# A change to a kernel

A Trainium2 kernel in raw Bass. Each change is traced through the code before it is run; then its result is given, and at the end why.

## The kernel

This version passes the check below. Parts that the changes do not touch are left out, as marked.

~~~python
from contextlib import ExitStack
import numpy as np
import concourse.bass as bass
import concourse.mybir as mybir
from concourse.alu_op_type import AluOpType as ALU
F32 = mybir.dt.float32
I32 = mybir.dt.int32
U32 = mybir.dt.uint32
ACT = mybir.ActivationFunctionType
AX = mybir.AxisListType
P = 128
B = 8
T = 256
# ... lines 14 to 16 left out
NC = D // P
N = 16
R = 64
RX = R + 1 + 2 * N
TAPS = 4
LR = 16
LRG = 32
GR = P // LRG
SLOTS = 32
E = 8
ER = 64
EK = E * ER // P
EG = E * ER
GX = EG // 2 + E
Q = 4
NQ = N // Q
QT = NQ * T
CHUNKS = B * NC
LAST = B - 1
LEAD = 20
# ... lines 37 to 43 stand in the diff
def u_chunks(i):
    b, c = split(i)
    if b == 0:
        if c == 0:
            return []
        if c <= 4:
            return [NC + 2 * (c - 1), NC + 2 * c - 1]
        if c <= 10:
            return [NC + 8 + (c - 5)]
        if c == 11:
            return [NC + 14, NC + 15]
    return [i + LEAD] if i + LEAD < CHUNKS else []
def part_job(i):
    b, c = split(i)
    return ((c - 8) // 4, (c - 8) % 4) if b == LAST and c >= 8 else None
def late_job(i):
    b, c = split(i)
    if b == 0:
        return {13: ("b2", 0, 0), 14: ("g", 0, 5), 15: ("g", 0, 6)}.get(c)
    f, j = b - 1, b + 2
# ... lines 64 to 73 left out
    if c == 11:
        return ("cond", j, 6) if j < B else None
    return {12: ("wb", f, 0), 13: ("A", f, 1), 14: ("wb", f, 1), 15: ("B", f, 0)}[c]
def small_job(i):
# ... lines 78 to 87 left out
    if c == 9 and j < B:
        return ("cond", j, 4)
    if c in (10, 11):
        return (("lg", "wT")[c - 10], f, 0)
# ... lines 92 to 94 left out
def half_job(i):
    b, c = split(i)
    if b == 0:
        if c == 2:
            return ("la", 2, 0)
        return ("cond", 2, c - 3) if 3 <= c <= 10 else None
# ... lines 101 to 103 left out
    if f == 0 and c == 1:
        return ("la", 3, 0)
    if j < B and c in (3, 5, 7, 8, 9, 11):
        return ("cond", j, {3: 0, 5: 1, 7: 2, 8: 3, 9: 5, 11: 7}[c])
    if c == 14 and b + 3 < B:
        return ("la", b + 3, 0)
# ... lines 110 to 115 left out
def small_turn(i):
    kind = small_job(i)[0] if small_job(i) else None
    return {"ms": 0, "wT": 2}.get(kind, 1)
def slot_jobs(i):
    return [j for j in (late_job(i), small_job(i), half_job(i), end_job(i)) if j]
LATE_JOBS = [("la", 1, 0), ("ms", 0, 0), ("dt", 0, 0)] + [late_job(i) for i in range(CHUNKS) if late_job(i)]
HALF_JOBS = [half_job(i) for i in range(CHUNKS) if half_job(i)]
SMALL_JOBS = [("la", 0, 0), ("xp", 0, 0), ("dt", 0, 1)]
for _i in range(CHUNKS):
# ... lines 125 to 132 left out
def job_tiles(job):
    kind, b, k = job
    if kind == "cond":
        return [("cond", b, k)]
# ... lines 137 to 149 left out
def slot_tiles(i):
    tiles = []
    for job in (late_job(i), small_job(i), half_job(i)):
        if job:
            tiles += job_tiles(job)
    if i == 0:
        tiles += [("cond", 1, m) for m in range(3, KH)]
    tiles += [("u", v, 0) for v in u_chunks(i)]
    if i + 1 < CHUNKS:
        tiles += [("gate", i + 1, 0)]
    if part_job(i):
        part, k = part_job(i)
        tiles += [("wo1" if part == 0 else "wo2", 2 * k, 0), ("wo1" if part == 0 else "wo2", 2 * k + 1, 0)]
    return tiles
PRO_TILES = [("cond", 0, m) for m in range(KH)] + [("u", v, 0) for v in range(NC)] + [("cond", 1, 0), ("cond", 1, 1),
    ("gate", 0, 0), ("cond", 1, 2)]
TAIL_TILES = [("wo3", m, 0) for m in range(PAIRS)] + [("A", LAST, m) for m in range(EK)] + [
    ("B", LAST, m) for m in range(PAIRS)]
TILES = list(PRO_TILES)
for _i in range(CHUNKS):
    TILES += slot_tiles(_i)
TILES += TAIL_TILES
TILE_NO = {t: n for n, t in enumerate(TILES)}
# ... lines 173 to 179 stand in the diff
        def sem(name):
            return ctx.enter_context(nc.semaphore(name))
        bc_rows = nc.dram_tensor("bc_rows", (B, 2 * N, T), F32, kind="Internal").ap()
        G_tiles = nc.dram_tensor("G_tiles", (EK, P, KH, P), F32, kind="Internal").ap()
        b2g_rows = nc.dram_tensor("b2g_rows", (B, LR, EG + E), F32, kind="Internal").ap()
# ... lines 185 to 191 stand in the diff
        A_sb = sb("A_sb", [P, NC * N])
        D_sb = sb("D_sb", [P, NC])
        cw = sb("cw", [P, NC, TAPS])
        cb = sb("cb", [P, NC])
        lnw = sb("lnw", [RX, 1])
        one64 = sb("one64", [P, 2])
        cond_bias = sb("cond_bias", [P, KH])
        base_bias = sb("base_bias", [P, KH])
        b2_gate = sb("b2_gate", [P, E])
        bias_gate = sb("bias_gate", [P, E])
        eps = sb("eps", [RX, 1])
        wt = sb("wt", [P, W_RING, KH, P])
        cA = sb("cA", [P, KH, LRG])
        cB = sb("cB", [P, H])
        c2A = sb("c2A", [P, KH, LRG])
        b2g = sb("b2g", [P, EG + E])
        xb = sb("xb", [P, KH, T])
        x2_flat = sb("x2", [P, KH * T + 4 * E])
        h0 = sb("h0", [P, 3, KH, T])
        u_sb = sb("u_sb", [P, U_RING, T])
        delta = sb("delta", [P, NC, T])
        yg_flat = sb("yg", [P, Y_RING * T + 4 * E])
        bc = sb("bc", [P, 2, N, T])
        st = sb("st", [P, ST_RING, NQ, T])
        w_sb = sb("w_sb", [P, 2, T])
        up = sb("up", [P, 2, T + TAPS - 1])
        qg = sb("qg", [P, 2, T])
        xs = sb("xs", [RX, T])
        sq = sb("sq", [RX, T])
        nrm = xs
        la = sb("la", [P, T])
        la2 = sb("la2", [P, T])
        hw = sb("hw", [P, EK, T])
        tmp = sb("tmp", [P, 2, 2, T])
        top = sb("top", [P, 2, E])
        tix = sb("tix", [P, 2, E], U32)
# ... lines 228 to 234 stand in the diff
        st_flat = st[:, :, :, :].rearrange("p a n t -> p (a n t)")
        def GTx(k):
            rows, n = (x2_flat, 0) if k < 4 else (yg_flat, NC * T)
            return rows[:, n + k % 4 * (EG + E):n + (k % 4 + 1) * (EG + E)]
        x7 = h0[:, 2, :, :]
        x7_flat = x7.rearrange("p k t -> p (k t)")
        def x_of(f):
            return x7 if f == LAST else x2[:, :, :]
        b2_all = hw_flat.rearrange("p (k b r) -> p k b r", b=B, k=KH)
        g_stage = yg_flat[:, (NC - 2) * T:NC * T]
        b2_stage = hw_flat[:, 0:EG]
        g_stage2 = hw_flat[:, EG:2 * EG]
        wx_all = st_flat[:, 0:NC * RX].rearrange("p (c r) -> p c r", c=NC)
        Tps = [ctx.enter_context(nc.psum_tensor(f"scan{i}", [P, QT], F32)) for i in range(2)]
        late, ubank, gbank, small = [ctx.enter_context(nc.psum_tensor(n, [P, 512], F32))
                                     for n in ("late", "ubank", "gbank", "small")]
        def quarter(r):
            return Tps[r // 2][:, (r % 2) * 512:(r % 2 + 1) * 512]
        def cond_home(j, m):
# ... lines 254 to 262 left out
        def part_home(i, h):
            if i == CHUNKS - 1:
# ... lines 265 to 281 left out
        B_ld = [sem(f"B_ld{i}") for i in range(Q)]
        C_ld = [sem(f"C_ld{i}") for i in range(Q)]
# ... lines 284 to 291 left out
        gate_mm = sem("gate_mm")
        q_done = sem("q_done")
        u_mm = sem("u_mm")
        u_ev = sem("u_ev")
        up_ev = sem("up_ev")
        conv_step = sem("conv_step")
        u_done = sem("u_done")
        late_mm = sem("late_mm")
        late_ev = sem("late_ev")
        small_mm = sem("small_mm")
        small_ev = sem("small_ev")
        half_mm = sem("half_mm")
        half_ev = sem("half_ev")
        act_step = sem("act_step")
        ln_done = sem("ln_done")
        r_done = sem("r_done")
        nrm_done = sem("nrm_done")
        sp_step = sem("sp_step")
        dadd_done = sem("dadd_done")
        dA_done = sem("dA_done")
# ... lines 312 to 320 stand in the diff
        soft = sem("soft")
        ex_done = sem("ex_done")
        wf_done = sem("wf_done")
        part_mm = sem("part_mm")
        part_ev = sem("part_ev")
        x7_ld = sem("x7_ld")
        t_mm = sem("t_mm")
        t_ev = sem("t_ev")
        t_la2 = sem("t_la2")
# ... lines 330 to 336 stand in the diff
                return half_mm, HALF_NO[job] + 1
            return (late_mm, LATE_NO[job] + 1) if job in LATE_NO else (small_mm, SMALL_NO[job] + 1)
        def emptied(job):
            if job in HALF_NO:
                return half_ev, HALF_NO[job] + 1
            return (late_ev, LATE_NO[job] + 1) if job in LATE_NO else (small_ev, SMALL_NO[job] + 1)
        def done_inc(job):
            return half_mm if job in HALF_NO else late_mm if job in LATE_NO else small_mm
        def ev_inc(job):
            return half_ev if job in HALF_NO else late_ev if job in LATE_NO else small_ev
        def home(job):
            return gbank[:, T:2 * T] if job in HALF_NO else late if job in LATE_NO else small
        def read_tile(tile):
            kind, a, k = tile
            if kind == "gate":
                return gate_mm, a + 1
            if kind == "u":
                return u_mm, a + 1
            if kind == "cond" and a < 2:
                return pc_mm, KH * a + k + 1
# ... lines 357 to 366 left out
            return made(JOB_OF[tile])
        def tile_src(tile):
# ... lines 369 to 373 left out
            if kind == "cond":
# ... lines 375 to 396 left out
        def _(sp):
# ... lines 398 to 421 left out
                    sp.dma_start(cB[g * LRG:g * LRG + LR, :], cond_B[bass.ds(rA, 1)].rearrange("a r o -> r (a o)")
                                 ).then_inc(condB_ld, 16)
            def load_cond(j):
                rA = load_factors(j)
                load_x(j)
                load_rows(j, rA)
            def load_ffn(f):
                r2 = sp.value_load(idx_sb[0:1, B + f:B + f + 1], min_val=0, max_val=SLOTS - 1)
                sp.dma_start(c2A[:, :, 0:LR], lora2_A[bass.ds(r2, 1)].rearrange("a p k r -> p (a k) r")).then_inc(ffn_ld, 16)
                for g in range(GR):
                    sp.dma_start(b2g[g * LRG:g * LRG + LR, :], b2g_rows[f]).then_inc(ffn_ld, 16)
            sp.dma_start(idx_sb[:, 0:B], idx_cond).then_inc(idx_ld, 16)
            sp.dma_start(idx_sb[:, B:2 * B], idx_cond2).then_inc(idx_ld, 16)
            load_x(0)
            sp.wait_ge(idx_ld, 32)
            sp.wait_ge(set_cond, 1)
            rA = load_factors(0)
            load_tile(PRO_TILES[0])
            load_rows(0, rA)
            sp.dma_start(cond_bias[:, :], cond_b).then_inc(cbias_ld, 16)
# ... lines 442 to 448 stand in the diff
                sp.dma_start(st_flat[:, h * NC // 2 * RX:(h + 1) * NC // 2 * RX], Wx[h]).then_inc(wx_ld, 16)
            for t in PRO_TILES[6:KH + 4]:
                load_tile(t)
            sp.wait_ge(pc_mm, KH)
            load_cond(1)
            for t in PRO_TILES[KH + 4:]:
                load_tile(t)
            for i in range(CHUNKS):
                b, c = split(i)
                if i == 2:
                    sp.wait_ge(pc_mm, 2 * KH)
                    load_cond(2)
                    sp.dma_start(x2_flat[:, :], GT_all[:, 0:4 * (EG + E)]).then_inc(gt_ld, 16)
                    sp.dma_start(yg_flat[:, NC * T:], GT_all[:, 4 * (EG + E):]).then_inc(gt_ld, 16)
                if i == 7:
                    for f in range(B):
                        r2 = sp.value_load(idx_sb[0:1, B + f:B + f + 1], min_val=0, max_val=SLOTS - 1)
                        sp.dma_start(b2_all[:, :, f:f + 1, :],
                                     lora2_B[bass.ds(r2, 1)].rearrange("a p k r -> p k a r")).then_inc(b2_ld, 16)
                if c == 13 and b + 3 < B:
                    sp.wait_ge(*made(("cond", b + 2, 7)))
# ... lines 470 to 473 left out
                if c == 3 and b > 0:
                    if b == 1:
                        sp.wait_ge(b2g_st, 32)
                        sp.wait_ge(bias_st, 32 * GR)
                        for g in range(GR):
                            row = g * LRG + LR + E
                            sp.dma_start(b2g[row:row + 1, :], bias_rows[g:g + 1, :]).then_inc(brow_ld, 16)
                            sp.dma_start(b2g[g * LRG + LR:g * LRG + LR + E, EG:EG + E], ident_in[0:E, 0:E]).then_inc(brow_ld, 16)
                    else:
                        sp.wait_ge(*made(("A", b - 2, 1)))
# ... lines 484 to 486 left out
            sp.wait_ge(*made(("A", LAST - 1, 1)))
# ... lines 488 to 491 left out
        def _(pe):
            mm = nc.tensor.matmul
            def adapter(job):
                j = job[1]
                pe.wait_ge(cond_ld, 32 * (j + 1))
                for k in range(KH):
                    g = k % GR * LRG
                    last = mm(home(job)[g:g + LRG, 0:T], cA[:, k, :], xb[:, k, :], start=(k < GR), stop=(k >= GR))
                last.then_inc(done_inc(job), 1)
            def cond_chunk(o, j, m):
                n = TILE_NO[("cond", j, m)]
                pe.wait_ge(*loaded(n))
                for k in range(KH):
                    mm(o, wt[:, n % W_RING, k, :], xb[:, k, :], start=(k == 0), stop=False)
                if m == 0:
                    pe.wait_ge(condB_ld, 16 * GR * (j + 1))
                    pe.wait_ge(*emptied(("la", j, 0)))
                return mm(o, cB[:, m * P:(m + 1) * P], la[:, :], start=False, stop=True)
# ... lines 510 to 517 left out
            def u_chunk(v):
# ... lines 519 to 522 left out
                for k in range(KH):
                    last = mm(o[:, 0:T], wt[:, n % W_RING, k, :], h0[:, b % 3, k, :], start=(k == 0), stop=(k == KH - 1))
                last.then_inc(u_mm, 1)
            def h0_ready(b):
                if b < 2:
                    pe.wait_ge(pc_ev, KH * (b + 1))
                elif b == 2:
                    pe.wait_ge(*emptied(("cond", 2, 7)))
                else:
                    for m in (4, 6, 7):
                        pe.wait_ge(*emptied(("cond", b, m)))
# ... lines 534 to 541 left out
            def gate_chunk(i):
# ... lines 543 to 545 left out
                for k in range(KH):
                    last = mm(ubank[:, T:2 * T], wt[:, n % W_RING, k, :], h0[:, b % 3, k, :],
                              start=(k == 0), stop=(k == KH - 1))
                last.then_inc(gate_mm, 1)
            def sum_states(i):
# ... lines 551 to 561 left out
                for k in range(2):
                    last = mm(gbank[:, 0:T], ident[:, :], st[:, n % ST_RING, k, :], start=(k == 0), stop=(k == 1))
                last.then_inc(id_mm, 1)
            def x_proj(job, cs):
                b = job[1]
                pe.wait_ge(u_done, NC * b + cs[-1] + 1)
                for c in cs:
# ... lines 569 to 571 left out
                    last = mm(home(job)[0:RX, 0:T], wx_tile(n)[:, c % 8, :], u_sb[:, (NC * b + c) % U_RING, :],
# ... lines 573 to 575 left out
            def mean_square(job):
                b = job[1]
                pe.wait_ge(act_step, b + 1)
                mm(home(job)[0:RX, 0:T], mean_w[:, :], sq[:, :], start=True, stop=True).then_inc(done_inc(job), 1)
            def dt_proj(job):
                b, j = job[1], job[2]
                pe.wait_ge(nrm_done, b + 1)
                for h in range(2):
                    c = 2 * j + h
                    last = mm(home(job)[:, h * T:(h + 1) * T], wdt[:, c * P:(c + 1) * P], nrm[0:R + 1, :],
                              start=True, stop=True)
                last.then_inc(done_inc(job), 1)
            def w_out(job, o):
                f, m = job[1], job[2]
                for h in range(2):
                    n = TILE_NO[("wout", f, 2 * m + h)]
                    pe.wait_ge(*loaded(n))
                    for k in range(KH):
                        if m == 0 and h == 1 and k == KH - 1:
                            pe.wait_ge(yg_done, NC * (f + 1))
                        last = mm(o, wt[:, n % W_RING, k, :], yg[:, (NC * f + h * KH + k) % Y_RING, :],
                                  start=(h == 0 and k == 0), stop=(h == 1 and k == KH - 1))
                return last
            def out_part(part, k, i):
                pe.wait_ge(yg_done, i)
                for h in range(2):
# ... lines 602 to 605 left out
                    for j in range(cs):
                        last = mm(o, wt[:, n % W_RING, j, :], yg[:, (NC * LAST + 8 * part + j) % Y_RING, :],
                                  start=(j == 0), stop=(j == cs - 1))
                last.then_inc(part_mm, 1)
            def adapter2(f, o):
                pe.wait_ge(ffn_ld, 16 * (1 + GR) * (f + 1))
                for k in range(KH):
                    g = k % GR * LRG
                    last = mm(o[g:g + LRG, :], c2A[:, k, :], x_of(f)[:, k, :], start=(k < GR), stop=(k >= GR))
                return last
            def logits(o):
                for tc in range(2):
                    tok = slice(tc * P, (tc + 1) * P)
                    last = mm(o[:, tc * E:(tc + 1) * E], la2[:, tok], b2g[:, EG:EG + E], start=True, stop=True)
                return last
            def expert_in(f, m, o):
                n = TILE_NO[("A", f, m)]
                pe.wait_ge(*loaded(n))
                for k in range(KH):
                    mm(o, wt[:, n % W_RING, k, :], x_of(f)[:, k, :], start=(k == 0), stop=False)
                return mm(o, b2g[:, m * P:(m + 1) * P], la2[:, :], start=False, stop=True)
            def expert_one(f, m, o):
                n = TILE_NO[("Bs", f, m)]
                pe.wait_ge(*loaded(n))
                for k in range(EK):
                    last = mm(o, wt[:, n % W_RING, k, :], hw[:, k, :], start=(k == 0), stop=(k == EK - 1))
                return last
            def transformed(rows, o1, o2):
                for kk in range(KH):
                    mm(o1, rows(kk), GTx(kk)[:, 0:GX], start=(kk == 0), stop=(kk == KH - 1))
                    last = mm(o2, rows(kk), GTx(kk)[:, GX:], start=(kk == 0), stop=(kk == KH - 1))
                return last
            def weights_t(o):
                for tc in range(2):
# ... lines 640 to 646 stand in the diff
                for k in range(EK):
                    last = mm(o, wt[:, n % W_RING, (m % 2) * EK + k, :], hw[:, k, :], start=(k == 0), stop=(k == EK - 1))
                return last
            def run(job, i):
                kind, b, k = job
                o = home(job)
                if job in SMALL_NO:
                    pe.wait_ge(small_ev, SMALL_NO[job])
                elif job in HALF_NO:
                    pe.wait_ge(half_ev, HALF_NO[job])
                    if job == ("la", 3, 0):
                        pe.wait_ge(*emptied(("g", 0, 7)))
                else:
                    pe.wait_ge(late_ev, LATE_NO[job])
                    if job == ("b2", 0, 0):
                        pe.wait_ge(*emptied(("g", 0, 4)))
                        for v in u_chunks(11):
                            pe.wait_ge(u_done, v + 1)
                inc = done_inc(job)
                if kind == "la":
                    adapter(job)
                elif kind == "cond":
                    if k == 0:
                        pe.wait_ge(*emptied(("la", b, 0)))
# ... lines 671 to 690 left out
                elif kind == "wT":
                    pe.wait_ge(wf_done, b + 1)
                    weights_t(o).then_inc(inc, 1)
                elif kind == "wb":
                    pe.wait_ge(*emptied(("wT", b, 0)))
# ... lines 696 to 721 left out
                else:
                    pe.wait_ge(half_ev, HALF_NO[("cond", 2, 7)] + 1)
                    pe.wait_ge(yg_done, i - 1)
                    for kk in range(KH):
                        g = kk % GR * LRG
                        mm(o[g:g + 1, 0:GX], base_bias[:, kk:kk + 1], GTx(kk)[:, 0:GX], start=(kk < GR), stop=(kk >= GR))
                    for kk in range(KH):
                        g = kk % GR * LRG
                        last = mm(gbank[g:g + 1, T:2 * T], base_bias[:, kk:kk + 1], GTx(kk)[:, GX:],
                                  start=(kk < GR), stop=(kk >= GR))
                    last.then_inc(inc, 1)
            def pro_x(c):
                if c == 0:
                    pe.wait_ge(*emptied(("la", 0, 0)))
                    pe.wait_ge(wx_ld, 32)
                pe.wait_ge(u_done, c + 1)
                last = mm(small[0:RX, 0:T], wx_all[:, c, :], u_sb[:, c, :], start=(c == 0), stop=(c == NC - 1))
                if c == NC - 1:
                    last.then_inc(small_mm, 1)
            adapter(("la", 0, 0))
# ... lines 742 to 750 left out
            adapter(("la", 1, 0))
            for c in range(NC - 4, NC):
                pro_x(c)
            pe.wait_ge(consts_ld, 16 * N_CONSTS)
            pe.wait_ge(*emptied(("la", 1, 0)))
# ... lines 756 to 764 left out
            for i in range(CHUNKS):
# ... lines 766 to 793 left out
                if i + 1 < CHUNKS:
# ... lines 795 to 797 left out
            i = CHUNKS - 1
            pe.wait_ge(add_done, 3 * i + 1)
            pe.wait_ge(yg_done, i)
            for q in range(2, Q):
                pe.wait_ge(mul_done, 4 * i + q + 1)
                for k in range(NQ):
                    last = mm(gbank[:, 0:T], ident[:, :], st[:, (4 * i + q) % ST_RING, k, :],
                              start=(q == 2 and k == 0), stop=(q == 3 and k == NQ - 1))
            last.then_inc(id_mm, 1)
            def out_rest(m, cs):
                n = TILE_NO[("wo3", m // 2, 0)]
                pe.wait_ge(*loaded(n))
                for c in cs:
                    last = mm(quarter(m % 4)[:, 0:T], wt[:, n % W_RING, (m % 2) * 4 + c - 12, :],
# ... lines 812 to 815 left out
            pe.wait_ge(yg_done, CHUNKS)
# ... lines 817 to 822 left out
            pe.wait_ge(*emptied(small_job(CHUNKS - 1)))
            adapter2(LAST, small[:, 0:T]).then_inc(t_la2, 1)
            for m in range(2):
# ... lines 826 to 828 left out
                for k in range(KH):
                    mm(expert[:, 0:T], wt[:, n % W_RING, k, :], x7[:, k, :], start=(k == 0), stop=False)
# ... lines 831 to 833 left out
                mm(expert[:, 0:T], b2g[:, m * P:(m + 1) * P], la2[:, :], start=False, stop=True).then_inc(t_mm, 1)
# ... lines 835 to 841 left out
            for m in range(KH):
# ... lines 843 to 846 left out
                for k in range(EK):
                    if m == 0:
                        pe.wait_ge(t_ev, KH + EK + k + 1)
                    last = mm(quarter(m % 4)[:, 0:T], wt[:, n % W_RING, (m % 2) * EK + k, :], hw[:, k, :],
# ... lines 851 to 853 left out
        def _(act):
            fn = nc.scalar.activation
            def adapter(job):
                act.wait_ge(*made(job))
                fn(la[:, :], home(job)[:, 0:T], ACT.Copy, scale=2.0).then_inc(ev_inc(job), 1)
# ... lines 859 to 877 left out
            def x_evac(job):
                act.wait_ge(*made(job))
                fn(sq[:, :], home(job)[0:RX, 0:T], ACT.Square, bias=one64[0:RX, 0:1]).then_inc(act_step, 1)
                fn(xs[:, :], home(job)[0:RX, 0:T], ACT.Identity, bias=one64[0:RX, 0:1]).then_inc(ev_inc(job), 1)
            def ms_evac(job):
                act.wait_ge(*made(job))
# ... lines 884 to 886 left out
            def dt_evac(job):
                b, j = job[1], job[2]
                n = 8 * b + j
                act.wait_ge(*made(job))
# ... lines 891 to 905 left out
            def load_rows(b, which, q):
                src = bc_rows[b:b + 1, which * N + q * NQ:which * N + (q + 1) * NQ, :].rearrange("a n t -> a (n t)")
                act.dma_start(bc[:, which, q * NQ:(q + 1) * NQ, :].rearrange("p n t -> p (n t)"),
                              src.to_broadcast([P, QT])).then_inc((B_ld, C_ld)[which][q], 16)
# ... lines 910 to 914 left out
            def load_C(b, q):
                act.wait_ge(bc_st, 16 * (b + 1))
                if b:
                    act.wait_ge(mul_done, 4 * (NC * b - 1) + q + 1)
# ... lines 919 to 930 left out
                act.dma_start(pair_of(x2, k), pair_of(x[f], k)).then_inc(x2_ld[k], 16)
            def evac(job, i=0):
                kind, b, k = job
                o = home(job)
                if kind == "la":
                    adapter(job)
                elif kind == "cond":
                    act.wait_ge(*made(job))
                    cond_evac(o[:, 0:T], b, k).then_inc(ev_inc(job), 1)
                elif kind == "xp":
                    x_evac(job)
                elif kind == "ms":
                    ms_evac(job)
                elif kind == "dt":
                    dt_evac(job)
                elif kind == "la2":
                    act.wait_ge(*made(job))
                    fn(la2[:, :], o[:, 0:T], ACT.Identity, bias=one64[:, 1:2]).then_inc(ev_inc(job), 1)
                elif kind == "A":
                    act.wait_ge(*made(job))
# ... lines 951 to 956 stand in the diff
                    if k:
                        act.wait_ge(G_st, 16 * k)
                    if k >= 5:
                        act.wait_ge(yg_done, i - 1)
                    stage = g_stage if k < 5 else g_stage2
                    fn(stage[:, 0:T], o[:, 0:T], ACT.Copy)
                    fn(c2A[:, k, LR:LR + E], o[:, T:GX], ACT.Copy)
                    fn(stage[:, T:2 * T], late[:, 0:T] if k < 5 else gbank[:, T:2 * T], ACT.Copy
                       ).then_inc(ev_inc(job), 1)
                    act.wait_ge(*emptied(job))
                    act.dma_start(G_tiles[:, :, k, :].rearrange("g p c -> p g c"),
                                  stage.rearrange("p (g c) -> p g c", g=EK)).then_inc(G_st, 16)
                elif kind in ("b2", "bias"):
                    stage, gate = (b2_stage, b2_gate) if kind == "b2" else (g_stage, bias_gate)
                    act.wait_ge(*made(job))
                    act.wait_ge(yg_done, i - 1)
                    if kind == "bias":
                        act.wait_ge(G_st, 16 * 5)
                    fn(stage[:, 0:T], o[:, 0:T], ACT.Copy)
# ... lines 976 to 978 left out
                    if kind == "b2":
                        rows = b2g_rows.rearrange("b r c -> (b r) c")
                        act.dma_start(rows[:, 0:EG], b2_stage).then_inc(b2g_st, 16)
                        act.dma_start(rows[:, EG:EG + E], b2_gate[:, :]).then_inc(b2g_st, 16)
                    else:
                        for g in range(GR):
                            row = slice(g * LRG, g * LRG + 1)
                            act.dma_start(bias_rows[g:g + 1, 0:EG], g_stage[row, :]).then_inc(bias_st, 16)
                            act.dma_start(bias_rows[g:g + 1, EG:EG + E], bias_gate[row, :]).then_inc(bias_st, 16)
            def decay(i, q):
# ... lines 989 to 992 left out
                if n >= 2:
                    act.wait_ge(mul_done, n - 1)
                else:
                    act.wait_ge(u_done, NC)
                t = Tps[q % 2][:, :].rearrange("p (n t) -> p n t", n=NQ)
                fn(t[:, :, 0], iota[:, 0:NQ], ACT.Copy, scale=0.0)
                for k in range(NQ):
                    col = c * N + q * NQ + k
                    last = fn(t[:, k, 1:T], delta[:, c, 1:T], ACT.Exp, scale=A_sb[:, col:col + 1])
# ... lines 1002 to 1004 left out
            def softmax_exp(f):
                act.wait_ge(soft, SOFT_STEPS * f + 2)
                o = gbank[:, T:2 * T] if f == LAST else small
                fn(o[:, 4 * E:6 * E], o[:, 2 * E:4 * E], ACT.Exp).then_inc(ex_done, 1)
            evac(("la", 0, 0))
# ... lines 1010 to 1013 left out
            act.wait_ge(consts_ld, 16 * N_CONSTS)
# ... lines 1015 to 1019 left out
            evac(("la", 1, 0))
# ... lines 1021 to 1034 left out
            for q in range(Q):
# ... lines 1036 to 1038 left out
            for i in range(CHUNKS):
# ... lines 1040 to 1100 left out
                if i + 1 < CHUNKS:
# ... lines 1102 to 1108 left out
                if i + 1 < CHUNKS:
# ... lines 1110 to 1126 left out
            fn(wT[:, :], ubank[0:E, 0:T], ACT.Copy).then_inc(t_wT, 1)
# ... lines 1128 to 1137 left out
        def _(dve):
            v_ = nc.vector
            def conv_tap(v, k):
# ... lines 1141 to 1145 left out
                v_.scalar_tensor_tensor(cv_home(v), up[:, e, k:k + T], cw[:, c, k:k + 1], cv_home(v), ALU.mult, ALU.add
                                        ).then_inc(conv_step, 1)
            def norm(b):
                dve.wait_ge(r_done, b + 1)
                dve.wait_ge(*emptied(("xp", b, 0)))
                v_.scalar_tensor_tensor(nrm[:, :], xs[:, :], lnw[:, 0:1], home(("ms", b, 0))[0:RX, 0:T], ALU.mult,
                                        ALU.mult).then_inc(nrm_done, 1)
                dve.wait_ge(nrm_done, b + 1)
                dve.sem_inc(ev_inc(("ms", b, 0)), 1)
            def plane(n):
                return st[:, n % ST_RING, :, :].rearrange("p n t -> p (n t)")
            def scan(i, q):
                n = 4 * i + q
                x_ = plane(n)
                dve.wait_ge(dA_done, n + 1)
                dve.wait_ge(dbu_done, n + 1)
                v_.tensor_tensor_scan(Tps[q % 2][:, :], Tps[q % 2][:, :], x_, 0.0, ALU.mult, ALU.add).then_inc(scan_done, 1)
            def mul(i, q):
                b, c = split(i)
                n = 4 * i + q
                if c == 0:
# ... lines 1167 to 1180 stand in the diff
                    dve.wait_ge(*made(half_job(i + 1)))
                v_.scalar_tensor_tensor(gbank[:, 0:T], u_sb[:, i % U_RING, :], D_sb[:, i % NC:i % NC + 1], gbank[:, 0:T],
                                        ALU.mult, ALU.add).then_inc(y_step, 1)
            def y_gate(i):
                dve.wait_ge(y_step, i + 1)
                v_.tensor_tensor(yg[:, i % Y_RING, :], qg[:, i % 2, :], gbank[:, 0:T], ALU.mult).then_inc(yg_done, 1)
            def evac(job):
                kind, f, k = job
                dve.wait_ge(*made(job))
                o = home(job)
                if kind == "wout":
                    if k % 2 == 0:
                        dve.wait_ge(x2_ld[k // 2], 16 * (f + 1))
                    v_.tensor_tensor(x2[:, k, :], x2[:, k, :], o[:, 0:T], ALU.add).then_inc(ev_inc(job), 1)
                elif kind == "wb":
                    dve.wait_ge(*emptied(("A", f, k)))
                    d = hw_flat[:, 2 * k * T:2 * (k + 1) * T]
                    v_.tensor_tensor(d, d, o[:, :], ALU.mult).then_inc(ev_inc(job), 1)
                elif kind == "Bs":
                    v_.tensor_tensor(x2[:, k, :], x2[:, k, :], o, ALU.add).then_inc(ev_inc(job), 1)
                else:
                    d = x2_flat[:, 2 * k * T:2 * (k + 1) * T]
                    v_.tensor_tensor(d, d, o[:, :], ALU.add).then_inc(ev_inc(job), 1)
# ... lines 1204 to 1206 left out
            def logit_tiles(f):
                o = logit_home(f)
                return [o[:, n * 2 * E:(n + 1) * 2 * E].rearrange("p (t e) -> p t e", t=2) for n in range(5)]
            def soft_max_in(f):
# ... lines 1211 to 1214 left out
                else:
                    dve.wait_ge(*made(("lg", f, 0)))
                v_.tensor_reduce(mx, lg, AX.X, ALU.max).then_inc(soft, 1)
                dve.wait_ge(soft, s0 + 1)
                for t in range(2):
                    last = v_.tensor_scalar(lm[:, t, :], lg[:, t, :], mx[:, t:t + 1], None, ALU.subtract)
                last.then_inc(soft, 1)
            def soft_max_step(f, n):
                s0 = SOFT_STEPS * f
                ex, oh0, oh1 = logit_tiles(f)[2:5]
                if n == 0:
                    dve.wait_ge(ex_done, f + 1)
                    for t in range(2):
                        last = v_.max(top[:, t, :], ex[:, t, :])
                    last.then_inc(soft, 1)
                elif n == 1:
                    dve.wait_ge(soft, s0 + 3)
                    v_.tensor_reduce(s2, top[:, :, 0:2], AX.X, ALU.add).then_inc(soft, 1)
                    for t in range(2):
                        last = v_.max_index(tix[:, t, :], top[:, t, :], ex[:, t, :])
                    last.then_inc(soft, 1)
                elif n == 2:
                    dve.wait_ge(soft, s0 + 5)
                    v_.reciprocal(rs, s2).then_inc(soft, 1)
                    v_.tensor_copy(tixf[:, :, :], tix[:, :, :]).then_inc(soft, 1)
                elif n == 3:
                    dve.wait_ge(soft, s0 + 7)
                    for t in range(2):
                        for i, o in enumerate((oh0, oh1)):
                            last = v_.tensor_scalar(o[:, t, :], iota[:, :], tixf[:, t, i:i + 1], top[:, t, i:i + 1],
                                                    ALU.is_equal, ALU.mult)
                    last.then_inc(soft, 1)
                elif n == 4:
                    dve.wait_ge(soft, s0 + 8)
                    both = logit_home(f)[:, 6 * E:10 * E].rearrange("p (i t e) -> p t e i", i=2, t=2)
                    v_.tensor_reduce(ex, both, AX.X, ALU.add).then_inc(soft, 1)
                else:
                    dve.wait_ge(soft, s0 + 9)
                    for t in range(2):
                        last = v_.tensor_scalar(wf[:, t, :], ex[:, t, :], rs[:, t:t + 1], None, ALU.mult)
# ... lines 1255 to 1259 left out
            v_.memset(cA[:, :, :], 0.0)
            v_.memset(cB[:, :], 0.0).then_inc(set_cond, 1)
            v_.memset(c2A[:, :, :], 0.0)
            v_.memset(b2g[:, :], 0.0)
            v_.memset(eps[:, :], 1e-6)
            v_.memset(up[:, :, :], 0.0).then_inc(set_up, 1)
            dve.wait_ge(consts_ld, 16 * N_CONSTS)
# ... lines 1267 to 1273 left out
            def take_rest(i):
                if part_job(i):
# ... lines 1276 to 1278 left out
                    v_.tensor_tensor(x7[:, 2 * k, :], x7[:, 2 * k, :], part_home(i, 0), ALU.add)
                    v_.tensor_tensor(x7[:, 2 * k + 1, :], x7[:, 2 * k + 1, :], part_home(i, 1), ALU.add
                                     ).then_inc(part_ev, 1)
                if small_job(i) and small_job(i)[0] == "B":
                    evac(small_job(i))
                if half_job(i) and half_job(i)[0] == "Bs":
                    evac(half_job(i))
            for i in range(CHUNKS):
                b, c = split(i)
                weigh = b and c == 11
                scan(i, 0)
                if i:
                    take_late(i - 1)
                if weigh:
                    soft_max_step(b - 1, 0)
                scan(i, 1)
                if i:
                    take_rest(i - 1)
                if weigh:
                    soft_max_step(b - 1, 1)
                mul(i, 0)
                if weigh:
                    soft_max_step(b - 1, 2)
# ... lines 1302 to 1308 stand in the diff
                if weigh:
                    soft_max_step(b - 1, 5)
                if i:
                    for v in u_chunks(i - 1):
                        for k in range(TAPS - 1):
                            conv_tap(v, k)
                if c == 13 and b < LAST:
                    norm(b + 1)
                scan(i, 3)
                if i == CHUNKS - 1:
                    y_sum(i - 1)
                    y_gate(i - 1)
                mul(i, 2)
                if b and c == 10:
                    soft_max_in(b - 1)
                mul(i, 3)
                if i and i < CHUNKS - 1:
                    if i == NC - 1:
                        dve.wait_ge(G_st, 16 * 5)
                        dve.wait_ge(bias_st, 32 * GR)
                    if i == NC + 1:
                        dve.wait_ge(*made(("g", 0, 7)))
                    y_sum(i - 1)
                    y_gate(i - 1)
            take_late(CHUNKS - 1)
            take_rest(CHUNKS - 1)
            y_sum(CHUNKS - 1)
            y_gate(CHUNKS - 1)
            for m in range(KH):
# ... lines 1338 to 1340 left out
                v_.tensor_tensor(x7[:, m, :], x7[:, m, :], quarter(m % 4)[:, 0:T], ALU.add).then_inc(t_ev, 1)
            soft_max_in(LAST)
            for n in range(6):
                soft_max_step(LAST, n)
            for m in range(EK):
                dve.wait_ge(t_mm, KH + EK + m + 1)
                dve.wait_ge(t_ev, KH + m + 1)
                v_.tensor_tensor(hw[:, m, :], hw[:, m, :], wb_home(m), ALU.mult).then_inc(t_ev, 1)
            for m in range(KH):
                dve.wait_ge(t_mm, KH + 2 * EK + m + 1)
                v_.tensor_tensor(x7[:, m, :], x7[:, m, :], quarter(m % 4)[:, 0:T], ALU.add).then_inc(t_ev, 1)
        @block.gpsimd
        def _(pool):
            tt = nc.gpsimd.tensor_tensor
            def weight(i):
                b, c = split(i)
                pool.wait_ge(dadd_done, 8 * b + c // 2 + 1)
                pool.wait_ge(u_done, i + 1)
                tt(w_sb[:, i % 2, :], delta[:, c, :], u_sb[:, i % U_RING, :], ALU.mult).then_inc(w_done, 1)
            def dbu(i, q):
                b, c = split(i)
                n = 4 * i + q
                if c == 0:
# ... lines 1364 to 1378 stand in the diff
                   ).then_inc(add_done, 1)
            def fold(i):
                t = st[:, (4 * i + 3) % ST_RING, :, :]
                pool.wait_ge(add_done, 3 * i + 2)
                tt(t[:, 0:2, :], t[:, 0:2, :], t[:, 2:4, :], ALU.add).then_inc(add_done, 1)
            def delta_add(b, j):
                pool.wait_ge(sp_step, 2 * (8 * b + j) + 2)
                tt(delta[:, 2 * j:2 * j + 2, :], delta[:, 2 * j:2 * j + 2, :], tmp[:, j % 2, :, :], ALU.add
                   ).then_inc(dadd_done, 1)
            delta_add(0, 0)
            weight(0)
            dbu(0, 0)
            delta_add(0, 1)
# ... lines 1392 to 1405 stand in the diff
def kernel(**inputs):
    import concourse.bacc as bacc
    from concourse.bass_utils import run_bass_kernel_spmd
    a = {k: np.asarray(v) for k, v in inputs.items()}
    def cols(v):
        return v.reshape(-1, P).T
    def tiles(w):
        o, i = w.shape
        return w.reshape(o // P, P, i // P, P).transpose(0, 3, 2, 1)
    mean = np.zeros((RX, RX), np.float32)
    for lo, hi in ((0, R), (R + 1, R + 1 + N), (R + 1 + N, RX)):
        mean[lo:hi, lo:hi] = 1.0 / (hi - lo)
    mean[R, R] = 1.0 - 1e-6
    one = np.ones((1,), np.float32)
    unit = np.zeros((P, 2), np.float32)
    unit[R, 0] = 1.0
    unit[LR + E::LRG, 1] = 1.0
# ... lines 1423 to 1429 stand in the diff
    ffn_b = a["L0_ffn_lora_B"].reshape(E, PAIRS, 2, P, ER)
    ffn_b = ffn_b.reshape(EK, 2, PAIRS, 2, P, ER).transpose(2, 1, 5, 3, 0, 4)
    lay = [
        ("x", a["x"].reshape(B, T, KH, P).transpose(0, 3, 2, 1)),
        ("idx_cond", a["itok_B_0_23"].reshape(1, B)),
        ("idx_cond2", a["itok_B_6_15"].reshape(1, B)),
        ("cond_W", tiles(a["L0_cond_W"])),
        ("cond_b", cols(a["L0_cond_b"])),
        ("cond_A", a["L0_cond_lora_As"].reshape(SLOTS, KH, P, LR).transpose(0, 2, 1, 3)),
        ("cond_B", a["L0_cond_lora_Bs"]),
        ("W_in", tiles(a["L0_attn_W_in"])),
        ("conv_w", a["L0_attn_conv_w"].reshape(NC, P, TAPS).transpose(1, 0, 2)),
        ("conv_b", cols(a["L0_attn_conv_b"])),
        ("Wx", wx),
        ("ln_w", np.concatenate([a["L0_attn_dt_ln_w"], one, a["L0_attn_b_ln_w"], a["L0_attn_c_ln_w"]]).reshape(RX, 1)),
        ("unit", unit),
        ("Wdt", np.concatenate([a["L0_attn_Wdt"].T, a["L0_attn_dt_bias"].reshape(1, D)], 0)),
        ("A_mat", a["L0_attn_A"].reshape(NC, P, N).transpose(1, 0, 2).reshape(P, NC * N)),
        ("D_par", cols(a["L0_attn_D_param"])),
        ("W_out", tiles(a["L0_attn_W_out"]).reshape(KH, P, 2, KH, P).transpose(0, 2, 1, 3, 4)),
        ("base_W", tiles(a["L0_cond2_base_weight"].T)),
        ("base_b", cols(a["L0_cond2_base_bias"])),
        ("lora2_A", a["L0_cond2_lora_A_w"].reshape(SLOTS, LR, KH, P).transpose(0, 3, 2, 1)),
        ("lora2_B", a["L0_cond2_lora_B_w"].reshape(SLOTS, KH, P, LR).transpose(0, 2, 1, 3)),
        ("GT_all", GT_all.reshape(P, KH * (EG + E))),
# ... lines 1455 to 1461 stand in the diff
    arrays, aps = {}, {}
    for name, v in lay:
        v = np.ascontiguousarray(v)
        arrays["in_" + name] = v
        aps[name] = nc.dram_tensor("in_" + name, v.shape, mybir.dt.from_np(v.dtype), kind="ExternalInput").ap()
    out = nc.dram_tensor("out", (B, P, KH, T), F32, kind="ExternalOutput").ap()
    build(nc, *[aps[n] for n, _ in lay], out)
    r = run_bass_kernel_spmd(nc, [arrays], core_ids=[0])
    got = r.results[0]["out"]
    return got.transpose(0, 3, 2, 1).reshape(B, T, H)
~~~

## The check

Each version is built for the chip and then run in the instruction-level simulator with its race detector on. The run must end, and the outputs must be finite and agree with the reference within bounds. A version can fail by a data race, a semaphore race, a deadlock, NaN or inf, wrong values, a read of memory that it has not written, or a refusal by the build. The simulator fills memory that was never written with NaN and refuses most reads of bytes that still belong to an earlier tile.

## Change 1, to the kernel above

~~~diff
--- before.py
+++ after.py
@@ -37,7 +37,7 @@
 W_RING = 6
 U_RING = 21
 Y_RING = 24
-ST_RING = 6
+ST_RING = 7
 PAIRS = KH // 2
 def split(i):
     return i // NC, i % NC
@@ -173,7 +173,7 @@
 JOB_OF = {t: job for job in LATE_JOBS + SMALL_JOBS + HALF_JOBS for t in job_tiles(job)}
 def build(nc, x, idx_cond, idx_cond2, cond_W, cond_b, cond_A, cond_B, W_in, conv_w, conv_b, Wx, ln_w, unit, Wdt,
           A_mat, D_par, W_out, base_W, base_b, lora2_A, lora2_B, GT_all, ffn_B,
-          ident_in, mean_in, sel_in, iota_in, out):
+          ident_in, mean_in, iota_in, out):
     with ExitStack() as ctx:
         def sb(name, shape, dt=F32):
             return ctx.enter_context(nc.sbuf_tensor(name, shape, dt))
@@ -185,7 +185,6 @@
         bias_rows = nc.dram_tensor("bias_rows", (GR, EG + E), F32, kind="Internal").ap()
         ident = sb("ident", [P, P])
         mean_w = sb("mean_w", [RX, RX])
-        sel = sb("sel", [E, EG])
         iota = sb("iota", [P, E])
         idx_sb = sb("idx_sb", [1, 2 * B], I32)
         wdt = sb("wdt", [R + 1, D])
@@ -228,7 +227,7 @@
         tixf = sb("tixf", [P, 2, E])
         wf = sb("wf", [P, 2, E])
         sc = sb("sc", [P, 3, 2])
-        wT = sb("wT", [E, T])
+        wT = la[0:E, :]
         x2 = x2_flat[:, 0:KH * T].rearrange("p (k t) -> p k t", k=KH)
         yg = yg_flat[:, 0:Y_RING * T].rearrange("p (k t) -> p k t", k=Y_RING)
         hw_flat = hw[:, :, :].rearrange("p k t -> p (k t)")
@@ -312,9 +311,9 @@
         w_done = sem("w_done")
         dbu_done = sem("dbu_done")
         scan_done = sem("scan_done")
-        prod_done = sem("prod_done")
         mul_done = sem("mul_done")
         add_done = sem("add_done")
+        acc_st = [sem(f"acc_st{i}") for i in range(2)]
         id_mm = sem("id_mm")
         y_step = sem("y_step")
         yg_done = sem("yg_done")
@@ -330,7 +329,7 @@
         t_lg = sem("t_lg")
         t_wT = sem("t_wT")
         block = ctx.enter_context(nc.Block())
-        N_CONSTS = 12
+        N_CONSTS = 11
         SOFT_STEPS = 10
         def made(job):
             if job in HALF_NO:
@@ -442,7 +441,7 @@
             for t in PRO_TILES[1:6]:
                 load_tile(t)
             for dst, src in ((cb, conv_b), (D_sb, D_par), (lnw, ln_w), (one64, unit), (mean_w, mean_in), (ident, ident_in),
-                             (A_sb, A_mat), (wdt, Wdt), (sel, sel_in), (iota, iota_in), (base_bias, base_b)):
+                             (A_sb, A_mat), (wdt, Wdt), (iota, iota_in), (base_bias, base_b)):
                 sp.dma_start(dst[:, :], src).then_inc(consts_ld, 16)
             sp.dma_start(cw[:, :, :], conv_w).then_inc(consts_ld, 16)
             for h in range(2):
@@ -640,7 +639,10 @@
                     last = mm(o[0:E, tc * P:(tc + 1) * P], wf[:, tc, :], ident[:, :], start=True, stop=True)
                 return last
             def weights_b(m, o):
-                return mm(o, sel[:, m * P:(m + 1) * P], wT[:, :], start=True, stop=True)
+                for e in range(2):
+                    pick = ident[0:E, 2 * m + e:2 * m + e + 1].to_broadcast([E, ER])
+                    last = mm(o[e * ER:(e + 1) * ER, :], pick, wT[:, :], start=True, stop=True)
+                return last
             def expert_out(f, m, o):
                 n = TILE_NO[("B", f, m // 2)]
                 pe.wait_ge(*loaded(n))
@@ -951,6 +953,8 @@
                     fn(hw_flat[:, 2 * k * T:2 * (k + 1) * T], o[:, :], ACT.Copy).then_inc(ev_inc(job), 1)
                 elif kind == "wT":
                     act.wait_ge(*made(job))
+                    if b + 3 < B:
+                        act.wait_ge(*made(("cond", b + 3, 7)))
                     fn(wT[:, :], o[0:E, 0:T], ACT.Copy).then_inc(ev_inc(job), 1)
                 elif kind == "g":
                     act.wait_ge(*made(job))
@@ -1167,14 +1171,7 @@
                     dve.wait_ge(C_ld[q], 16 * (b + 1))
                 dve.wait_ge(scan_done, n + 1)
                 cq = bc[:, 1, q * NQ:(q + 1) * NQ, :].rearrange("p n t -> p (n t)")
-                if q == 1:
-                    v_.tensor_tensor(Tps[1][:, :], Tps[1][:, :], cq, ALU.mult).then_inc(prod_done, 1)
-                else:
-                    v_.tensor_tensor(plane(n), Tps[q % 2][:, :], cq, ALU.mult).then_inc(mul_done, 1)
-            def add_first(i):
-                dve.wait_ge(prod_done, i + 1)
-                dve.wait_ge(mul_done, 4 * i + 1)
-                v_.tensor_tensor(plane(4 * i + 1), Tps[1][:, :], plane(4 * i), ALU.add).then_inc(mul_done, 1)
+                v_.tensor_tensor(plane(n), Tps[q % 2][:, :], cq, ALU.mult).then_inc(mul_done, 1)
             def y_sum(i):
                 dve.wait_ge(id_mm, i + 1)
                 if i + 1 < CHUNKS and half_job(i + 1):
@@ -1302,7 +1299,6 @@
                 mul(i, 1)
                 if weigh:
                     soft_max_step(b - 1, 3)
-                add_first(i)
                 if weigh:
                     soft_max_step(b - 1, 4)
                 scan(i, 2)
@@ -1364,15 +1360,24 @@
                     pool.wait_ge(B_ld[q], 16 * (b + 1))
                 if q == 0:
                     pool.wait_ge(w_done, i + 1)
-                if q == 2 and i:
-                    pool.wait_ge(mul_done, 4 * i - 2)
-                if q == 1 and i >= 2:
+                if q == 2 and i >= 2:
                     pool.wait_ge(id_mm, i - 1)
+                if q == 3 and i:
+                    pool.wait_ge(acc_st[0], 16 * i)
                 tt(st[:, n % ST_RING, :, :], w_sb[:, i % 2:i % 2 + 1, :].to_broadcast([P, NQ, T]),
                    bc[:, 0, q * NQ:(q + 1) * NQ, :], ALU.mult).then_inc(dbu_done, 1)
+            def add_dma(i, k):
+                n = 4 * i + k
+                pool.wait_ge(mul_done, n + 1)
+                if k == 2:
+                    pool.wait_ge(acc_st[0], 16 * (i + 1))
+                pool.dma_start(st[:, n % ST_RING, :, :], st[:, (n - 1) % ST_RING, :, :], accum_op=ALU.add
+                               ).then_inc(acc_st[k - 1], 16)
             def add(i, k):
                 n = 4 * i + k
-                if k == 3:
+                if k == 2:
+                    pool.wait_ge(acc_st[0], 16 * (i + 1))
+                else:
                     pool.wait_ge(add_done, 3 * i + 1)
                 pool.wait_ge(mul_done, n + 1)
                 tt(st[:, n % ST_RING, :, :], st[:, n % ST_RING, :, :], st[:, (n - 1) % ST_RING, :, :], ALU.add
@@ -1392,14 +1397,16 @@
             for q in range(1, Q):
                 dbu(0, q)
             for i in range(CHUNKS):
+                last = i + 1 == CHUNKS
+                add_dma(i, 1)
                 for b, j in softplus_of(i - 1):
                     delta_add(b, j)
-                if i + 1 < CHUNKS:
+                if not last:
                     weight(i + 1)
                     for q in range(3):
                         dbu(i + 1, q)
                 add(i, 2)
-                if i + 1 < CHUNKS:
+                if not last:
                     add(i, 3)
                     fold(i)
                     dbu(i + 1, 3)
@@ -1423,7 +1430,6 @@
     wx = a["L0_attn_Wx"]
     wx = np.concatenate([wx[:R], np.zeros((1, D), np.float32), wx[R:]], 0).reshape(RX, 2, NC // 2, P)
     wx = wx.transpose(1, 3, 2, 0).reshape(2, P, NC // 2 * RX)
-    sel = np.repeat(np.eye(E, dtype=np.float32), ER, axis=1)
     experts = a["L0_ffn_lora_A"].reshape(E * ER, KH, P).transpose(2, 1, 0)
     gate_t = a["L0_ffn_gate_w"].reshape(E, KH, P).transpose(2, 1, 0)
     GT_all = np.concatenate([experts[:, :, 0:EG // 2], gate_t, experts[:, :, EG // 2:]], 2)
@@ -1455,7 +1461,6 @@
         ("ffn_B", ffn_b.reshape(PAIRS, P, 2 * EK, P)),
         ("ident", np.eye(P, dtype=np.float32)),
         ("mean", mean),
-        ("sel", sel),
         ("iota", np.tile(np.arange(E, dtype=np.float32), (P, 1))),
     ]
     nc = bacc.Bacc("TRN2", target_bir_lowering=False, num_devices=1, dynamic_dma_scratch_size=1024)
~~~

### Trace

1. Diff hunks in order.
   - `ST_RING` 6 to 7, so `plane(n)` sits in slot n % 7.
   - `sel_in`, the `sel` buffer and its load are dropped; `N_CONSTS` 12 to 11.
   - `wT` becomes the alias `la[0:E, :]`.
   - `prod_done` is removed; `acc_st[0..1]` are added.
   - `weights_b` becomes two 64-row matmuls on a broadcast column of `ident`.
   - The ACT `wT` evacuation gains a wait on `made(("cond", b + 3, 7))`.
   - `mul` is uniform over q, and `add_first` is gone from DVE.
   - Pool `dbu` waits are rearranged; `add_dma` is added; `add(i, 2)` waits on `acc_st[0]`.
   - The Pool loop starts each trip with `add_dma(i, 1)`.
   - The host side drops `sel`.

2. Constants. The list now holds cb, D_sb, lnw, one64, mean_w, ident, A_sb, wdt, iota, base_bias: 10, and `cw` makes 11. `N_CONSTS = 11` agrees. The `lay` tail is ffn_B, ident, mean, iota, matching the signature.

3. Space. One `st` slot adds 4096 B; `sel` frees 2048 and `wT` 1024, so growth is 1024 B. The left-out sizes follow from use: KH = 8, NC = 16, H = 1024, D = 2048.
   - Small items from ident through eps, with wdt 8192 and A_sb 1024: 10740.
   - wt 24576, cA 1024, cB 4096, c2A 1024, b2g 2080: running 43540.
   - xb 8192, x2 8320, h0 24576, u_sb 21504, delta 16384: 122516.
   - yg 24704, bc 32768, st 28672: 208660.
   - w_sb 2048, up 2072, qg 2048, xs and sq 2048, la and la2 2048, hw 4096, tmp 4096: 227116.
   - top, tix, tixf, wf 256 and sc 24: 227396.

   The Trainium skill's SBUF page gives 224 KiB = 229376 active, less a descriptor scratch, here 1024: 228352. The spare is at most 956 B. Rounding each tensor to 32 B adds 124. It fits narrowly.

4. `mul_done` counts. Formerly mul q=0, `add_first`, q=2, q=3 gave four per chunk. Now the four muls give four, in the order 0, 1, 2, 3. So `mul_done >= 4i+2` means mul(i,1) completed. `decay` waits `mul_done >= n - 1`, the release of `Tps[q % 2]` by mul n-2; for n = 3 that is 2, mul(0,1). No other printed line names `prod_done`.

5. Can a `dbu` overwrite a live slot? The former occupant is n-7.
   - q=0: plane 4(i-2)+1, last read by `add(i-2, 2)`; `add(i-2, 3)` waited for its `add_done`, earlier on Pool.
   - q=1: plane 4(i-2)+2, read by `add(i-2, 3)`; `fold` waited `add_done >= 3(i-2)+2`.
   - q=2: plane 4(i-2)+3, read by PE's state sum; `id_mm >= i-1` covers it. For i=2, n=10 takes slot 3, plane 3, wait 1.
   - q=3: plane 4(i-1), read by the DMA; `acc_st[0] >= 16 * i` covers it. For i=1, n=7 takes slot 0, wait 16.
   - Middle trip i=64, q=2: n=258, slot 6; occupant 251 = 4·62+3, wait 63. Last trip i=127, q=3: n=511, slot 0; occupant 504 = 4·126, wait 2032.

   Planes 0 to 6 need no wait against earlier planes. `wx_all` occupies 1552 floats, slots 0 and 1, as before. Closed for each q.

6. The accumulating DMA. `add_dma(i, 1)` waits `mul_done >= 4i+2`, so both source and destination planes have been written. It is issued from Pool, where the skill's DMA page places accumulate; fp32 both sides, distinct slots, every element named once. That page also warns that another access to the destination during the accumulate loses data. The next user is `add(i, 2)`, which waits `acc_st[0] >= 16 * (i + 1)`. Could two in-flight DMAs share the semaphore? `add_dma(i+1, 1)` follows `add(i, 2)` on Pool, so one is outstanding at most. `acc_st[1]` is never used. Descriptors: 128 rows of 4096 B make about 8 data entries per engine on the write side, plus completion; with one DMA in flight a 1024 B scratch appears adequate, though the builder's accounting is not printed.

7. The sum. DMA: plane 4i+1 = p0+p1. `add(i,2)`: plane 4i+2 = p0+p1+p2. `add(i,3)` and `fold` finish as before. For chunk 127, `add(i,2)` gives `add_done` 3·127+1, PE's wait, and PE sums planes 4i+2 and 4i+3. Complete, nothing twice.

8. Does the head-of-trip DMA deadlock Pool? Pool now stops before `weight(i+1)` until mul(i,1). That needs scan(i,0) and scan(i,1), hence dbu(i,0) and dbu(i,1), issued in trip i-1, and decays of chunk i, whose delta must already exist because `weight(i)` waited on it in trip i-1. The delayed `delta_add` jobs are those of `softplus_of(i - 1)`. The old Pool stopped at dbu(i+1,2) on the same mul count. Whether ACT could need a delayed `dadd_done` before decay(i,1) lies in left-out lines. dbu(i+1,2) needs `id_mm >= i`, the sum of chunk i-1, whose fold ended in trip i-1; no printed cycle.

9. The alias `wT` on `la`. For f = b_cur-1 with b_cur < LAST, wT is made in slot 11 and `wb` runs in slots 12 and 14. `la` of j = f+3 is last used by cond(j, 6) (late, slot 11) and cond(j, 7) (half, slot 11). The new wait names chunk 7 only. Is chunk 6 earlier on PE? The PE order is left out, but `slot_tiles` orders late, small, half through the weight ring, and SP treats `made(("cond", b + 2, 7))` as the end of the conds before reloading. Matmuls complete in program order, so 7 covers 6.
   In the other direction, `("la", b+3)` is a half job in slot 14 beside `wb(f,1)`. ACT writes `la` after `made(la)`, which follows `wb` on PE under the same order. For f=5, 6 and the tail no cond remains.
   Could ACT's wait stall? cond 7 on PE needs half-bank evacuations of earlier slots, not `wT`.

10. `weights_b`. pick[k, r] = ident[k, 2m+e], so rows e·64.. receive wT[2m+e]; `sel` gave expert 2m + p//64, the same. K = 8 at partition 0; outputs start at 0 and 64, legal column tiles. The two `start=True` clear different quadrants of the bank. `last` carries the increment, and matmuls finish in order. The stationary's step-0 free dimension stays in one partition; the Trainium skill does not say that a zero step is refused.

11. Forecast. The riskiest new access is the SBUF accumulate onto plane 4i+1, closed by `pool.wait_ge(acc_st[0], 16 * (i + 1))` in `add`; next is `la` shared with `wT`, closed by the cond-7 wait and PE order. What remains is the spare of at most 956 B, the descriptor scratch and left-out ordering, none showing a fault. The version is expected to pass.

Verdict before the run: it passes the check (chance of passing: 80 in 100).

### Result

The version passed the check.

## Why change 1 passed

A near version failed with a data race:

~~~text
RaceCondition: Single-core race (core 0)
READ(st) without proper synchronization with prior op WRITE(st) which is Pool instruction #1220, but this READ is only synchronized with Pool instructions through #1219.
Prior Instruction I-21708 :  PL TensorTensor wait:S[mul_done]>=512 out=[dt.float32@st_set:[[7168, 128], [1, 1024]]] in=[dt.float32@st_set:[[7168, 128], [1, 1024]], dt.float32@st_set+6144:[[7168, 128], [1, 1024]]] op=AluOpType.add  update:S[add_done]++1
[cut]
~~~

From that version to this one:

~~~diff
--- before.py
+++ after.py
@@ -1392,7 +1392,8 @@
                    ).then_inc(dadd_done, 1)
             delta_add(0, 0)
+            weight(0)
+            dbu(0, 0)
             delta_add(0, 1)
-            weight(0)
-            for q in range(Q):
+            for q in range(1, Q):
                 dbu(0, q)
             for i in range(CHUNKS):
@@ -1406,7 +1407,7 @@
                         dbu(i + 1, q)
                 add(i, 2)
-                add(i, 3)
-                fold(i)
                 if not last:
+                    add(i, 3)
+                    fold(i)
                     dbu(i + 1, 3)
 def kernel(**inputs):
~~~

The place that could most easily break is the last chunk, where PE does not wait for a folded sum. Its block waits `add_done, 3 * i + 1`, which is 382 for i = 127, and `mul_done` up to 512. It then sums all four rows of planes 510 and 511 through `ident`. Pool must therefore stop after `add(127, 2)`. The line that keeps this is `if not last:` above `add(i, 3)` and `fold(i)`.

The near version ran both on every trip. The message's prior op waits `S[mul_done]>=512`, writes `st` at offset 0 and reads it at 6144. With 1024 floats a slot those are slots 0 and 6, planes 511 and 510, so the op is `add(127, 3)`. The reader's line is cut; likely it is the PE matmul on plane 511, synchronised only through the preceding Pool instruction, `add(127, 2)`.

Deciding rule, from code and message: a read on another engine, with no barrier between, needs a wait that covers the last write, and 382 covers only the first add. Had the add landed first, PE would have counted plane 510 twice (not run). The kernel before the change carries the same guard as `if i + 1 < CHUNKS:`.

The accumulate onto plane 4i+1 is held by `add`'s wait on `acc_st[0]`. A chip run is not run.

The trace in hindsight. The forecast was right. Step 7 decided it: `add_done` 3·127+1 = 382, with PE summing planes 510 and 511. It did not quote the `if not last:` that keeps Pool off plane 511, so the near version's risk was met only in its result. Recounts agree: step 3's 227396 B and spare of at most 956 B, step 5's wait of 2032, step 9's slots. Step 3 infers H, D and KH from use; steps 8 and 9 rest on left-out ACT and PE lines; step 6's scratch remark is a guess. For the build and simulator, the pass settles the space, the scratch and the zero-step `pick`.

To carry over. When a reduction chain is rearranged, check the last trip separately: compare the count its consumer waits for with every write the producer still makes to the planes it reads.
